# Overlapping the hand-over between the two GNN layers: early x reload, reordered ScalarE and VectorE work on seeds and table splits, and per-unit waits in the first gather

A Trainium2 kernel in raw Bass, reviewed for correctness before it was run.

## The reference

~~~python
import numpy as np
import jax
import jax.numpy as jnp
def _softmax(x, axis=-1):
    return jax.nn.softmax(x, axis=axis)
def _gelu(x):
    return jax.nn.gelu(x, approximate=True)
def _silu(x):
    return jax.nn.silu(x)
def _sigmoid(x):
    return jax.nn.sigmoid(x)
def _layernorm(x, axis=-1, eps=1e-05):
    m = jnp.mean(x, axis=axis, keepdims=True)
    v = jnp.var(x, axis=axis, keepdims=True)
    return (x - m) / jnp.sqrt(v + eps)
def _scatter_add(tgt, idx, src, axis=0):
    return tgt.at[idx].add(src)
def _segment_sum(src, seg, n):
    return jax.ops.segment_sum(src, seg, n)
kernel_name = 'mk_gnn_preln_d2_gnn_r8_0fe3b5'
def setup_inputs(seed: int=0):
    np.random.seed(seed)
    _w = jnp.asarray
    def _rec_inputs():
        import jax
        import jax.numpy as jnp
        _gk = jax.random.key(seed)
        x = -0.0005121 + 1.001 * jax.random.normal(jax.random.fold_in(_gk, 1), (6250, 64), jnp.float32)
        src = jax.random.randint(jax.random.fold_in(_gk, 2), (200000,), 0, 6250, jnp.int32)
        dst = jnp.minimum((6250 * jax.random.uniform(jax.random.fold_in(_gk, 3), (200000,)) ** 2.0).astype(jnp.int32), 49999)
        _o = jnp.argsort(dst, stable=True)
        src = src[_o]
        dst = dst[_o]
        edge_attr_64 = -2.25437e-05 + 0.999858 * jax.random.normal(jax.random.fold_in(_gk, 12), (200000, 64), jnp.float32)
        edge_weight = jax.random.uniform(jax.random.fold_in(_gk, 13), (200000,), jnp.float32, 0.0, 1)
        return (x, src, dst, edge_attr_64, edge_weight)
    x, src, dst, edge_attr_64, edge_weight = _rec_inputs()
    def _L0_gnn_setup():
        import jax, jax.numpy as jnp
        import numpy as np
        N_NODES = 6250
        N_EDGES = 100000
        D_IN = 64
        D_OUT = 64
        key = jax.random.key(seed)
        k_x, k_src, k_dst, k_w, k_b = jax.random.split(key, 5)
        x = jax.random.normal(k_x, (N_NODES, D_IN), dtype=jnp.float32)
        edge_src = jax.random.randint(k_src, (N_EDGES,), 0, N_NODES, dtype=jnp.int64)
        edge_dst = jax.random.randint(k_dst, (N_EDGES,), 0, N_NODES, dtype=jnp.int64)
        edge_w = jnp.ones((N_EDGES,), dtype=jnp.float32)
        W = jax.random.normal(k_w, (D_IN, D_OUT), dtype=jnp.float32) * (1.0 / np.sqrt(D_IN))
        b = jax.random.normal(k_b, (D_OUT,), dtype=jnp.float32) * 0.01
        return {'x': x, 'edge_src': edge_src, 'edge_dst': edge_dst, 'edge_w': edge_w, 'W': W, 'b': b}
    _L0_gnn_all = _L0_gnn_setup()
    _L0_gnn_in = {k: v for k, v in _L0_gnn_all.items() if k in ('W', 'b')}
    del _L0_gnn_all
    def _L1_gnn_setup():
        import jax, jax.numpy as jnp
        import numpy as np
        N_NODES = 12500
        N_EDGES = 125000
        D_NODE = 64
        D_EDGE = 64
        key = jax.random.key(seed)
        ks = jax.random.split(key, 8)
        node_features = jax.random.normal(ks[0], (N_NODES, D_NODE), dtype=jnp.float32)
        edge_features = jax.random.normal(ks[1], (N_EDGES, D_EDGE), dtype=jnp.float32)
        src = jax.random.randint(ks[2], (N_EDGES,), 0, N_NODES)
        tgt = jax.random.randint(ks[3], (N_EDGES,), 0, N_NODES)
        fan_msg = D_NODE + D_EDGE
        W_msg = jax.random.uniform(ks[4], (fan_msg, D_NODE), dtype=jnp.float32, minval=-1.0 / np.sqrt(fan_msg), maxval=1.0 / np.sqrt(fan_msg))
        b_msg = jnp.zeros((D_NODE,), dtype=jnp.float32)
        W_upd = jax.random.uniform(ks[5], (D_NODE, D_NODE), dtype=jnp.float32, minval=-1.0 / np.sqrt(D_NODE), maxval=1.0 / np.sqrt(D_NODE))
        b_upd = jnp.zeros((D_NODE,), dtype=jnp.float32)
        eps = jnp.zeros((1,), dtype=jnp.float32)
        return {'node_features': node_features, 'edge_features': edge_features, 'W_msg': W_msg, 'b_msg': b_msg, 'W_upd': W_upd, 'b_upd': b_upd, 'eps': eps, 'src': src, 'tgt': tgt}
    _L1_gnn_all = _L1_gnn_setup()
    _L1_gnn_in = {k: v for k, v in _L1_gnn_all.items() if k in ('W_msg', 'b_msg', 'W_upd', 'b_upd', 'eps')}
    del _L1_gnn_all
    return {'x': x, 'src': src, 'dst': dst, 'edge_attr_64': edge_attr_64, 'edge_weight': edge_weight, 'L0_gnn_W': _L0_gnn_in['W'], 'L0_gnn_b': _L0_gnn_in['b'], 'L1_gnn_W_msg': _L1_gnn_in['W_msg'], 'L1_gnn_b_msg': _L1_gnn_in['b_msg'], 'L1_gnn_W_upd': _L1_gnn_in['W_upd'], 'L1_gnn_b_upd': _L1_gnn_in['b_upd'], 'L1_gnn_eps': _L1_gnn_in['eps']}
def reference(x, src, dst, edge_attr_64, edge_weight, L0_gnn_W, L0_gnn_b, L1_gnn_W_msg, L1_gnn_b_msg, L1_gnn_W_upd, L1_gnn_b_upd, L1_gnn_eps):
    import jax
    import jax.numpy as jnp
    def _L0_gnn_ref(x, edge_src, edge_dst, edge_w, W, b):
        import jax, jax.numpy as jnp
        import numpy as np
        N_NODES = 6250
        N_EDGES = 100000
        D_IN = 64
        D_OUT = 64
        h = x @ W + b
        msgs = edge_w[:, None] * h[edge_src]
        agg = jax.ops.segment_sum(msgs, edge_dst, num_segments=N_NODES)
        deg = jax.ops.segment_sum(edge_w, edge_dst, num_segments=N_NODES)
        agg = agg / (deg[:, None] + 1e-06)
        return jax.nn.relu(agg)
    def _L1_gnn_ref(node_features, edge_features, W_msg, b_msg, W_upd, b_upd, eps, src, tgt):
        import jax, jax.numpy as jnp
        import numpy as np
        N_NODES = 12500
        N_EDGES = 125000
        D_NODE = 64
        D_EDGE = 64
        src_feats = node_features[src]
        msg_in = jnp.concatenate([src_feats, edge_features], axis=-1)
        messages = jax.nn.gelu(msg_in @ W_msg + b_msg)
        agg = jax.ops.segment_sum(messages, tgt, num_segments=node_features.shape[0])
        h = (1.0 + eps) * node_features + agg
        out = jax.nn.gelu(h @ W_upd + b_upd)
        return out
    h = jnp.maximum(_layernorm(x, axis=-1), 0.0)
    x = x + _L0_gnn_ref(h, src, dst, edge_weight, L0_gnn_W, L0_gnn_b)
    h = jnp.maximum(_layernorm(x, axis=-1), 0.0)
    x = x + _L1_gnn_ref(h, edge_attr_64, L1_gnn_W_msg, L1_gnn_b_msg, L1_gnn_W_upd, L1_gnn_b_upd, L1_gnn_eps, src, dst)
    return x
_drawn_inputs = setup_inputs
def setup_inputs(seed=0):
    import zlib
    import numpy as np
    out = dict(_drawn_inputs(seed))
    spreads = {'L1_gnn_b_msg': (0.0, 0.1), 'L1_gnn_b_upd': (0.0, 0.382)}
    factors = {'edge_weight': 3.58, 'L0_gnn_b': 8.0}
    for name, (base, spread) in spreads.items():
        noise = np.random.default_rng([zlib.crc32(name.encode()), seed]).standard_normal(out[name].shape)
        drawn = base * np.exp(spread * noise) if base else spread * noise
        out[name] = jnp.asarray(drawn.astype(out[name].dtype))
    for name, factor in factors.items():
        out[name] = (out[name] * factor).astype(out[name].dtype)
    return out
~~~

## The kernel before

This version passed the check below.

Parts that the change does not touch are left out, as marked.

~~~python
import concourse.bass as bass
from concourse import mybir
from contextlib import ExitStack
def two_layer_gnn(
    nc: bass.Bass,
    x: bass.AP,
    src: bass.AP,
    dst: bass.AP,
    edge_attr: bass.AP,
    edge_weight: bass.AP,
    W0: bass.AP,
    b0: bass.AP,
    W_msg: bass.AP,
    b_msg: bass.AP,
    W_upd: bass.AP,
    b_upd: bass.AP,
    eps: bass.AP,
    out: bass.AP,
):
    fp32 = mybir.dt.float32
    i32 = mybir.dt.int32
    u16 = mybir.dt.uint16
# ... lines 23 to 25 left out
    ALU = mybir.AluOpType
    ACT = mybir.ActivationFunctionType
    AX = mybir.AxisListType
    N, D = x.shape
    E = src.shape[0]
    P = 128
    NB = -(-N // P)
    FULL = N // P
    TAIL = N - FULL * P
    KB = 7
    UNITS = NB // KB
    assert UNITS * KB == NB and FULL == NB - 1 and TAIL > 0
    KD = KB * D
    FIRST = UNITS // 2 + 1
    J = 8
    G = P * J
    SLOTS = 4
    NG = -(-E // G)
    NG = -(-NG // SLOTS) * SLOTS
    BODIES = NG // SLOTS
    LAST = NG - 1
    assert (NG - 1) * G < E <= NG * G
    TWICE = NG * G - E
    assert TWICE % J == 0
    WIN = 72
    MAXW = -(-N // WIN)
    DA = D + 1
    HALF = (P, NG - P)
    ROWS2 = (HALF[1] - 1) // 16 * 16
    LN_EPS = 1e-5
    DEG_EPS = 1e-6
    JG = J - 1
    EXTRA = ((1, 1), (1, 1))
    YS = 2
    TWOS = BODIES // 2
    assert BODIES % 2 == 1 and not EXTRA[0][YS // 2] == 0
    JP = [[JG - (s % 2 == 1 and EXTRA[layer][s // 2]) for s in range(SLOTS)] for layer in range(2)]
    JPY = [JP[0], [JP[0][s] - (s == YS) for s in range(SLOTS)]]
    GATHERED = [TWOS * (JPY[0][s] + JPY[1][s]) + JPY[0][s] for s in range(SLOTS)]
    SPLIT = 3
    PAIRS = NG // 2
    PE2 = 2 * P
    PE3 = 3 * P
    h0_table = nc.dram_tensor("h0_table", (N, D), fp32, kind="Internal").ap()
    p1_table = nc.dram_tensor("p1_table", (N, D), fp32, kind="Internal").ap()
    last_src = nc.dram_tensor("last_src", (2, KB, NG, P), i16, kind="Internal").ap()
    QB = (KB + 1) // 2
    BANK = 512
    assert QB * P == BANK and KB * DA <= BANK
    CONSTS = 7
    ctx = ExitStack()
    with ctx:
        def sb(name, shape, dt=fp32):
            return ctx.enter_context(nc.sbuf_tensor(name, shape, dt))
        def sem(name):
            return ctx.enter_context(nc.semaphore(name))
# ... lines 82 to 90 left out
        eps_sb = sb("eps_sb", [P, 1])
        scale1 = sb("scale1", [P, 1])
        node_f = sb("node_f", [P, UNITS])
        parts = sb("parts", [P, NB, SPLIT * D], bf16)
# ... lines 95 to 131 left out
        msg = room[:, 2 * J * D:].rearrange("p (i e) -> p i e", i=2)
        hT = room[:, 0:2 * BANK].rearrange("p (i q e) -> p i q e", i=2, q=QB)
        dw = sb("dw", [P, SLOTS, 2, J])
        onehot = sb("onehot", [P, 2, J, WIN])
# ... lines 136 to 147 left out
        ps = ctx.enter_context(nc.psum_tensor("ps", [P, 8, 512], fp32))
# ... lines 149 to 153 left out
        psN = [ps[:, 1 + i, 0:KD] for i in range(2)]
        psH = [ps[:, 5 + i, :].rearrange("p (q e) -> p q e", q=QB) for i in range(2)]
        psP = [ps[:, 7 * i, 0:KD] for i in range(2)]
        psS = ps[:, 7, :]
# ... lines 158 to 188 left out
        s_x1 = sem("x1_ready")
        s_ht = sem("h1_transposed")
        s_htc = sem("h1_T_copied")
        s_seed = sem("sums_seeded")
        s_scale = sem("scale_ready")
        s_cleared = sem("weight_sums_cleared")
        s_last = sem("last_sources_ready")
        s_lastw = sem("last_sources_written")
        s_bc = [[sem(f"src_broadcast{n}_{i}") for i in range(2)] for n in range(2)]
        s_pick = [sem("pick0_ready"), sem("pick1_ready")]
        s_picked = [sem("picked0"), sem("picked1")]
        s_prow = [sem("picked_rows0_ready"), sem("picked_rows1_ready")]
        s_xpicked = [sem("extra0_picked"), sem("extra1_picked")]
        s_xrow = [sem("extra0_rows_ready"), sem("extra1_rows_ready")]
        s_bcy = sem("src_y_broadcast")
        s_ypick = sem("pick_y_ready")
        s_ypicked = sem("y_picked")
        s_yrow = sem("y_rows_ready")
        s_hi = [sem("high_part0"), sem("high_part1")]
        s_rest = [sem("rest_part0"), sem("rest_part1")]
        s_mid = [sem("middle_part0"), sem("middle_part1")]
        s_parts = [sem("parts0_ready"), sem("parts1_ready")]
        s_tab = sem("table1_multiplied")
        s_tabc = sem("table1_copied")
        s_idx = [sem(f"idx_ready{s}") for s in range(SLOTS)]
        s_gat = [sem(f"gathered{s}") for s in range(SLOTS)]
# ... lines 215 to 241 left out
        def unit(t, u):
            return t[:, u * KB:(u + 1) * KB, :]
        def nodes(u):
            return sums_sb[0:D, u * KB * P:(u + 1) * KB * P].rearrange("f (n p) -> f n p", p=P)
        def block_nodes(n):
            return sums_sb[:, n * P:(n + 1) * P]
        @block.sync
        def _(sp):
# ... lines 250 to 256 left out
            def load_edges(to, a, loaded):
# ... lines 258 to 262 left out
                sp.dma_start(to[HALF[1] - 1:HALF[1], 1, :],
                             a[E - G:E].rearrange("(r e) -> r e", e=G)).then_inc(loaded, 16)
            def load_x(u):
                if u < UNITS - 1:
                    sp.dma_start(unit(x_sb, u), blocks(x, u * KB, (u + 1) * KB)).then_inc(s_x[u], 16)
# ... lines 268 to 270 left out
            for u in range(UNITS - 1):
                load_x(u)
            sp.wait_ge(s_pad, 1)
            load_x(UNITS - 1)
            load_edges(src_raw, src, s_src)
            load_edges(dst_raw, dst, s_dst)
# ... lines 277 to 314 left out
            def load_ea(g, s):
                at = E - G if isinstance(g, int) and g == LAST else g * G
                v = edge_attr[bass.ds(at, G), :].rearrange("(p j) d -> p (j d)", j=J)
                sp.dma_start(ea[:, s, :], v).then_inc(s_ea[s], 16)
# ... lines 319 to 324 left out
                v = last_src[0].rearrange("k g e -> k (g e)")[:, bass.ds((c * (2 * SLOTS) + (SLOTS + YS)) * P, P)]
                sp.dma_start(src_y[:, :, 0:P], v.rearrange("(a k) n -> a k n", a=1).to_broadcast([P, KB, P])
                             ).then_inc(s_bcy, 16)
            sp.wait_ge(s_pick[0], 1)
            load_bc(0, 2, 0)
            sp.wait_ge(s_tabw[0], (UNITS + 1) * 16)
            sp.wait_ge(s_parts[0], UNITS)
            load_y(0)
            with sp.Fori(0, TWOS - 1) as c:
                for s in (0, 2):
                    next_bc(0, c * 2, s)
                next_bc(0, c * 2 + 1, 0)
                sp.wait_ge(s_ypick, c + 1)
                load_y(c + 1)
                next_bc(0, c * 2 + 1, 2)
            for s in (0, 2):
                next_bc(0, BODIES - 3, s)
            next_bc(0, BODIES - 2, 0)
            sp.wait_ge(s_pick[0], PAIRS)
            for i in range(2):
                load_bc(1, i, i)
            sp.wait_ge(s_pad, 2)
            for u in range(UNITS):
                load_x(u)
            sp.wait_ge(s_pick[1], 1)
            load_bc(1, 2, 0)
            for u in range(UNITS):
                sp.wait_ge(s_tabc, u + 1)
                store(p1_table, u, s_tabw[1])
            with sp.Fori(0, BODIES - 2) as b:
                for s in range(SLOTS):
                    sp.wait_ge(s_et, b * SLOTS + (s + 1))
                    load_ea((b + 1) * SLOTS + s, s)
                    if s % 2 == 0:
                        next_bc(1, b, s)
            for s in range(SLOTS):
                sp.wait_ge(s_et, (BODIES - 2) * SLOTS + s + 1)
                load_ea((BODIES - 1) * SLOTS + s, s)
                if s == 0:
                    next_bc(1, BODIES - 2, 0)
            for u in range(UNITS):
                sp.wait_ge(s_fin, u + 1)
# ... lines 367 to 369 left out
        def _(pool):
# ... lines 371 to 385 left out
            for layer, table in ((0, h0_table), (1, p1_table)):
                if layer == 1:
                    pool.wait_ge(s_agg, UNITS)
                    nc.gpsimd.memset(sums_sb[D:DA, :], 0.0).then_inc(s_cleared, 1)
                pool.wait_ge(s_tabw[layer], (UNITS + 1) * 16)
                def gathers(turn, tiles):
# ... lines 392 to 402 left out
                if layer == 0:
                    with pool.Fori(0, TWOS) as c:
                        for odd in range(2):
                            gathers(pool.snap(c * 2 + (odd + 1)), JPY[odd])
# ... lines 407 to 412 left out
        def _(act):
            def copy_dw(layer, g, slot):
                if layer == 0:
                    nc.scalar.copy(dw[:, slot, 1, :].unsqueeze(2), w_tab[:, :, bass.ds(g, 1)])
                nc.scalar.copy(dw[:, slot, 0, :].unsqueeze(2), dst_tab[:, :, bass.ds(g, 1)]).then_inc(s_dw[layer], 1)
            def copy_idx(g, s):
                nc.scalar.copy(idx[:, s, :].unsqueeze(2), src_tab[:, :, bass.ds(g, 1)]).then_inc(s_idx[s], 1)
            def square(layer, u):
                act.wait_ge(s_sub[layer], u + 1)
                if u >= 2:
                    act.wait_ge(s_var[layer], u - 1)
                nc.scalar.activation(sq[:, u % 2, :, :], unit(h_sb, u), ACT.Square).then_inc(s_sq[layer], 1)
            def root(layer, u):
                at = slice(u * KB, (u + 1) * KB)
                act.wait_ge(s_var[layer], u + 1)
                nc.scalar.activation(ln_m[:, 2, at], ln_m[:, 1, at], ACT.Sqrt, bias=ln_eps[:, 0:1],
                                     scale=1.0 / D).then_inc(s_std[layer], 1)
            def high(layer, u):
                nc.scalar.copy(unit(parts, u)[:, :, 0:D], unit(h_sb, u)).then_inc(s_hi[layer], 1)
            def middle(layer, u):
                act.wait_ge(s_rest[layer], u + 1)
                nc.scalar.copy(unit(parts, u)[:, :, D:2 * D], sq[:, u % 2, :, :]).then_inc(s_mid[layer], 1)
            def take(first, to, done):
                for half in range(2):
                    r = HALF[half]
                    act.wait_ge(s_tr, first + half + 1)
                    for m in range(2):
                        last = nc.scalar.copy(
                            to[:, 4 * m:4 * m + 4, half * P:half * P + r],
                            psR[half][:, m, :].rearrange("p (j g) -> p j g", g=P)[:, :, 0:r])
                    last.then_inc(done, 1)
            for u in range(UNITS + 1):
                if u < UNITS:
                    square(0, u)
                if u:
                    root(0, u - 1)
            take(0, src_tab, s_srct)
            act.wait_ge(s_srct, 2)
            for s in range(SLOTS):
                copy_idx(s, s)
            for half in range(2):
                r = HALF[half]
                v = src_f[0:r, half, :].rearrange("r (p j) -> r j p", j=J)[:, JG - 1:J, :]
                for k in range(KB):
                    last = nc.scalar.activation(src_last[0:r, half, :, k, :], v, ACT.Copy, bias=-float(k * P))
            last.then_inc(s_last, 1)
            act.wait_ge(s_h[0], UNITS)
            for u in range(UNITS):
                high(0, u)
            take(2, dst_tab, s_dwt)
            for u in range(UNITS):
                middle(0, u)
            take(4, w_tab, s_dwt)
            act.wait_ge(s_tables, 1)
# ... lines 467 to 469 left out
            def hot(layer, b, s):
                act.wait_ge(s_dw[layer], b * SLOTS + (s + 1))
                act.wait_ge(s_done, b * SLOTS + (layer * NG + s + 1))
                for j in range(J):
                    last = nc.scalar.activation(hots[s][:, j, :], iota[:, :], ACT.Abs, scale=-1.0,
                                                bias=dw[:, s, 0, j:j + 1])
                last.then_inc(s_dist[layer], 1)
                act.wait_ge(s_dist[layer], b * SLOTS + (s + 1))
                nc.scalar.activation(hots[s], hots[s], ACT.Relu, scale=-1.0,
                                     bias=1.0).then_inc(s_oh[layer], 1)
            act.wait_ge(s_zero, 1)
            act.wait_ge(s_tabw[0], (UNITS + 1) * 16)
            act.wait_ge(s_parts[0], UNITS)
            def first(c, odd, last_body):
                b = c * 2 + odd
                for s in range(SLOTS):
# ... lines 486 to 493 left out
                    act.wait_ge(s_prow[0], g + 2)
                    if s % 2 and EXTRA[0][s // 2]:
                        act.wait_ge(s_xrow[0], extras(0, b, s // 2))
                    if odd and s == YS:
                        act.wait_ge(s_yrow, c + 2)
                    for j in range(J):
                        last = nc.scalar.activation(wrows[s][:, j, :], rows[:, s, j, :], ACT.Copy,
                                                    scale=dw[:, s, 1, j:j + 1])
                    last.then_inc(s_used[s], 1)
                    act.wait_ge(s_done, g + 3)
                    if last_body and s >= 2:
                        copy_dw(1, s - 2, s - 2)
                    else:
                        copy_dw(0, g + 2, (s + 2) % SLOTS)
            with act.Fori(0, TWOS) as c:
                for odd in range(2):
                    first(c, odd, False)
            first(TWOS, 0, True)
            act.wait_ge(s_scale, 1)
            for u in range(UNITS + 3):
                if u >= 3:
                    v = u - 3
                    act.wait_ge(s_ht, v + 1)
                    if v >= 2:
                        act.wait_ge(s_tab, v - 1)
                    nc.scalar.copy(hT[:, v % 2, 0:QB - 1, :], psH[v % 2][:, 0:QB - 1, :])
                    nc.scalar.copy(hT[0:D, v % 2, QB - 1, :], psH[v % 2][0:D, QB - 1, :]).then_inc(s_htc, 1)
                if u < UNITS:
                    square(1, u)
                if 1 <= u <= UNITS:
                    root(1, u - 1)
                if u >= 3:
                    act.wait_ge(s_htc, v + 1)
                    nc.scalar.activation(nodes(v)[:, 0:KB:2, :], hT[0:D, v % 2, :, :], ACT.Copy,
                                         scale=scale1[0:D, 0:1])
                    nc.scalar.activation(nodes(v)[:, 1:KB:2, :], hT[D:P, v % 2, 0:QB - 1, :], ACT.Copy,
                                         scale=scale1[D:P, 0:1]).then_inc(s_seed, 1)
            act.wait_ge(s_picked[0], NG)
            for u in range(UNITS):
                act.wait_ge(s_tabc, u + 1)
                high(1, u)
                if u:
                    middle(1, u - 1)
            middle(1, UNITS - 1)
            def message(b, s):
                act.wait_ge(s_et, b * SLOTS + (s + 1))
                nc.scalar.copy(eT[:, :], psT[:, :]).then_inc(s_etc, 1)
                hot(1, b, s)
                act.wait_ge(s_used[s], b + (1 + BODIES + 1))
                nc.scalar.activation(msgs[s], pre[:, s % 2, :], ACT.Gelu_apprx_tanh).then_inc(s_msg, 1)
            act.wait_ge(s_tabw[1], (UNITS + 1) * 16)
            act.wait_ge(s_parts[1], UNITS)
            with act.Fori(0, BODIES - 1) as b:
                for s in range(SLOTS):
                    message(b, s)
                    act.wait_ge(s_done, b * SLOTS + (NG + s + 3))
                    copy_dw(1, b * SLOTS + (s + 2), (s + 2) % SLOTS)
                    copy_idx((b + 1) * SLOTS + s, s)
            for s in range(SLOTS):
                message(BODIES - 1, s)
                if s < 2:
                    act.wait_ge(s_done, 2 * NG - SLOTS + s + 3)
# ... lines 556 to 560 left out
        def _(pe):
# ... lines 562 to 581 left out
            turn(dst_f, 0, psR[0])
            pe.wait_ge(s_srct, 2)
            turn(dst_f, 1, psR[1])
            pe.wait_ge(s_rowf, 1)
            nc.tensor.matmul(psS[:, 0:NG], ones_row[:, :], row_f[:, 0, :],
                             start=True, stop=True).then_inc(s_base_ps, 1)
            pe.wait_ge(s_wt, 64)
            for half in range(2):
                pe.wait_ge(s_dwt, half + 1)
                turn(w_raw, half, psR[half])
            def gather(layer, b, s, shift):
                g = b * SLOTS + (s + shift)
                pair = 2 * b + (s + shift) // 2
                at = (s + shift) % 2 * P
                pe.wait_ge(s_pick[layer], pair + 1)
                if shift:
                    pe.wait_ge(s_prow[layer], g)
                for n in range(NB):
                    last = nc.tensor.matmul(psG[(s + shift) % 2], pick[layer][(s + shift) // 2 % 2][:, n, at:at + P],
                                            parts[:, n, :], start=(n == 0), stop=(n == NB - 1))
                last.then_inc(s_picked[layer], 1)
            def extra(layer, i, half):
                for n in range(half * NB // 2, (half + 1) * NB // 2):
                    last = nc.tensor.matmul(psX, pick[layer][i][:, n, PE2:PE3], parts[:, n, :],
                                            start=(n == 0), stop=(n == NB - 1))
                return last
            def next_gathers(layer, b, s):
                i = (s + 1) // 2 % 2
                if s % 2:
                    gather(layer, b, s, 1)
                    if EXTRA[layer][i]:
                        pe.wait_ge(s_xrow[layer], extras(layer, b + (s + 1) // SLOTS, i) - 1)
                        extra(layer, i, 0)
                else:
                    if EXTRA[layer][i]:
                        extra(layer, i, 1).then_inc(s_xpicked[layer], 1)
                    gather(layer, b, s, 1)
            def gather_y(c):
                pe.wait_ge(s_ypick, c + 1)
                pe.wait_ge(s_yrow, c + 1)
                for n in range(NB):
                    last = nc.tensor.matmul(psY, pick_y[:, n, :], parts[:, n, :], start=(n == 0), stop=(n == NB - 1))
                last.then_inc(s_ypicked, 1)
            def product(layer, s, lhs, width, sets, done):
                for j in range(J):
# ... lines 627 to 630 left out
            def window(layer, b, s, lhs, width, sets):
                pe.wait_ge(s_oh[layer], b * SLOTS + (s + 1))
                pe.wait_ge(s_acc[layer], b * SLOTS + (s + 1))
                product(layer, s, lhs, width, sets, s_win)
            def more_flags(b):
                return pe.value_load(row_i[0:1, bass.ds(b * SLOTS, 1), 3], min_val=0, max_val=2 ** SLOTS - 1)
            def more_windows(layer, b, s, lhs, width, sets, more):
                g = b * SLOTS + s
                with pe.If((more & (1 << s)) > 0):
                    count = pe.value_load(row_i[0:1, bass.ds(g, 1), 1], min_val=1, max_val=MAXW)
                    before = pe.value_load(row_i[0:1, bass.ds(g, 1), 2], min_val=0, max_val=MAXW * NG)
                    with pe.Fori(0, count - 1) as i:
                        pe.wait_ge(s_more_oh[layer], before + i + 1)
                        product(layer, s, lhs, width, sets, s_more_win)
            idle = ident[:, :].bitcast(bf16)
            def busy(n):
                for _ in range(n):
                    nc.tensor.matmul(psG[0], idle[:, 0:P], idle[:, 0:SPLIT * D], start=True, stop=True)
            pe.wait_ge(s_parts[0], UNITS)
            pe.wait_ge(s_dwt, 4)
            gather(0, 0, 0, 0)
            if EXTRA[0][0]:
                extra(0, 0, 0)
            pe.wait_ge(s_tables, 1)
            def first(c, odd, last_body):
                b = c * 2 + odd
                for s in range(SLOTS):
                    if not (last_body and s == SLOTS - 1):
                        next_gathers(0, b, s)
                    if odd and s == YS - 2:
                        gather_y(c)
                    if s == 0:
                        more = more_flags(b)
                    if last_body and s == SLOTS - 1:
                        pe.wait_ge(s_prow[0], NG)
                        busy(28)
                    if s % 2:
                        for r in (s - 1, s):
                            pe.wait_ge(s_used[r], b + 2)
                            window(0, b, r, lambda j, r=r: wrows[r][:, j, :], DA, 1)
                        for r in (s - 1, s):
                            more_windows(0, b, r, lambda j, r=r: wrows[r][:, j, :], DA, 1, more)
            with nc.Fori(0, TWOS, engines=(mybir.EngineType.PE,), hint_back_edge=True) as c:
                for odd in range(2):
                    first(c, odd, False)
            first(TWOS, 0, True)
            pe.wait_ge(s_done, NG + SLOTS)
            pe.wait_ge(s_acc[0], NG + 2)
            pe.wait_ge(s_w, 16 * 11)
            def sums_product(u, rows_of, W, width, to):
                for k in range(KB):
                    last = nc.tensor.matmul(to[:, k * width:(k + 1) * width], block_nodes(u * KB + k)[0:rows_of, :], W,
                                            start=True, stop=True)
                return last
            for u in range(UNITS + 4):
                if u < UNITS:
                    if u >= 2:
                        pe.wait_ge(s_x1, u - 1)
                    sums_product(u, DA, W0_sb[:, :], DA, psU[u % 2]).then_inc(s_agg, 1)
                busy(16)
                if 3 <= u < UNITS + 3:
                    v = u - 3
                    pe.wait_ge(s_h[1], v + 1)
                    if v >= 2:
                        pe.wait_ge(s_htc, v - 1)
                    for q in range(QB):
                        w = min(2, KB - 2 * q) * D
                        last = nc.tensor.transpose(psH[v % 2][0:w, q, :],
                                                   unit(h_sb, v)[:, 2 * q:min(2 * q + 2, KB), :].rearrange(
                                                       "p n d -> p (n d)"), ident[:, :])
                    last.then_inc(s_ht, 1)
                if u >= 4:
                    v = u - 4
                    pe.wait_ge(s_htc, v + 1)
                    if v >= 2:
                        pe.wait_ge(s_tabc, v - 1)
                    for q in range(QB):
                        w = min(2, KB - 2 * q) * D
                        last = nc.tensor.matmul(psP[v % 2][:, q * P:q * P + w], hT[0:w, v % 2, q, :],
                                                W1a_sb[0:w, 0:w], start=True, stop=True)
                    last.then_inc(s_tab, 1)
            def edge_transpose(b, s, shift):
                slot = (s + shift) % SLOTS
                g = b * SLOTS + (s + shift)
                pe.wait_ge(s_ea[slot], (b + (s + shift) // SLOTS + 1) * 16)
                if shift:
                    pe.wait_ge(s_etc, g)
                for q in range(J // 2):
                    last = nc.tensor.transpose(psT[:, q * P:(q + 1) * P], ea[:, slot, q * P:(q + 1) * P],
                                               ident[:, :])
                last.then_inc(s_et, 1)
            def edge_product(b, s, shift):
                g = b * SLOTS + (s + shift)
                pe.wait_ge(s_etc, g + 1)
                if shift:
                    pe.wait_ge(s_used[s], b + (1 + BODIES + 1))
                for q in range(J // 2):
                    last = nc.tensor.matmul(psM[:, q * P:(q + 1) * P], eT[:, q * P:(q + 1) * P],
                                            W1b_sb[:, :], start=True, stop=True)
                last.then_inc(s_em, 1)
            pe.wait_ge(s_tabc, UNITS)
            edge_transpose(0, 0, 0)
            pe.wait_ge(s_parts[1], UNITS)
            gather(1, 0, 0, 0)
            if EXTRA[1][0]:
                extra(1, 0, 0)
            edge_product(0, 0, 0)
            def second(b, last_body):
                for s in range(SLOTS):
                    if not (last_body and s == SLOTS - 1):
                        edge_transpose(b, s, 1)
                        if last_body and s == 1:
                            gather(1, b, s, 1)
                        elif not (last_body and s == 2):
                            next_gathers(1, b, s)
                    last_group = last_body and s == SLOTS - 1
                    if last_group:
                        pe.wait_ge(s_prow[1], NG)
                        busy(28)
                    if s % 2:
                        pe.wait_ge(s_msg, b * SLOTS + (s + 1 + 2))
                        for r in (s - 1, s):
                            window(1, b, r, lambda j, r=r: msgs[r][:, j * D:(j + 1) * D], D, 2)
                    if not last_group:
                        edge_product(b, s, 1)
                    if s == 0:
# ... lines 757 to 765 left out
            for u in range(UNITS):
                if u >= 2:
                    pe.wait_ge(s_fin_b, u - 1)
                sums_product(u, P, Wu_sb[:, :], D, psN[u % 2]).then_inc(s_fin_mm, 1)
                busy(5)
        @block.vector
        def _(dve):
# ... lines 773 to 800 left out
            def normed(layer, u):
                dve.wait_ge(s_std[layer], u + 1)
                step(nc.vector.reciprocal(m(3, u), m(2, u)))
                nc.vector.scalar_tensor_tensor(out=unit(h_sb, u), in0=unit(h_sb, u), scalar=0.0,
                                               in1=mb(3, u), op0=ALU.max, op1=ALU.mult).then_inc(s_h[layer], 1)
            def rest(layer, u):
                dve.wait_ge(s_hi[layer], u + 1)
                if u >= 2:
                    dve.wait_ge(s_parts[layer], u - 1)
                nc.vector.tensor_tensor(sq[:, u % 2, :, :], unit(h_sb, u), unit(parts, u)[:, :, 0:D],
                                        ALU.subtract).then_inc(s_rest[layer], 1)
            def low(layer, u):
                dve.wait_ge(s_mid[layer], u + 1)
                nc.vector.tensor_tensor(unit(parts, u)[:, :, 2 * D:3 * D], sq[:, u % 2, :, :],
                                        unit(parts, u)[:, :, D:2 * D], ALU.subtract).then_inc(s_parts[layer], 1)
            for u in range(UNITS + 2):
                if u < UNITS:
# ... lines 818 to 856 left out
            meta(nc.vector.tensor_copy(row_i[:, :, 3], row_f[:, 2, :]))
            rest(0, 0)
            rest(0, 1)
            dve.wait_ge(s_base_ps, 1)
            meta(nc.vector.tensor_copy(base_bc[:, :], psS[:, 0:NG]))
# ... lines 862 to 879 left out
            def next_pick(layer, b, s):
                if s % 2:
                    dve.wait_ge(s_picked[layer], b * SLOTS + (s + 1))
                    dve.wait_ge(s_pick[layer], 2 * b + (s + 3) // 2)
                    sources(layer, (s + 3) // 2 % 2, b + ((s + 3) // 4 + 1))
# ... lines 885 to 887 left out
            def second_pick(layer):
                dve.wait_ge(s_pick[layer], 1)
                sources(layer, 1, 1)
                pick_half(layer, 1, 0)
            def picked_rows(layer, b, s, shift):
                slot = (s + shift) % SLOTS
                dve.wait_ge(s_picked[layer], b * SLOTS + (s + shift + 1))
                nc.vector.tensor_reduce(rows[:, slot, JG, 0:D], psG[slot % 2].rearrange("p (q d) -> p d q", q=SPLIT),
                                        AX.X, ALU.add).then_inc(s_prow[layer], 1)
# ... lines 897 to 908 left out
            def y_rows(c):
                dve.wait_ge(s_ypicked, c + 1)
                nc.vector.tensor_reduce(rows[:, YS, JG - 1, 0:D], psY.rearrange("p (q d) -> p d q", q=SPLIT),
                                        AX.X, ALU.add).then_inc(s_yrow, 1)
# ... lines 913 to 941 left out
            for u in range(UNITS):
                low(0, u)
                if u + 2 < UNITS:
                    rest(0, u + 2)
            dve.wait_ge(s_tr, 6)
            sources(0, 0, 1)
# ... lines 948 to 952 left out
            def first(c, odd, last_body):
                b = c * 2 + odd
                for s in range(SLOTS):
                    if not last_body or s == 0:
                        next_pick(0, b, s)
                    if s == 0:
                        more = more_flags(b)
                    if last_body and s == 0:
                        nc.vector.memset(x_sb[:, FULL, :], 0.0).then_inc(s_pad, 1)
                    if s % 2 == 0:
                        base0 = base_of(b, s)
                    else:
                        base1 = base_of(b, s)
                    if last_body and s == 2:
                        pick_half(1, 0, 1)
                    if not (last_body and s == SLOTS - 1):
                        if s % 2 == 0 and EXTRA[0][s // 2]:
                            extra_rows(0, b, s)
                        picked_rows(0, b, s, 1)
                    if odd and s == YS - 1:
                        y_rows(c)
                    if not odd and not last_body and s % 2:
                        pick_y_part(c, s // 2 * (UNITS // 2), UNITS // 2 if s == 1 else UNITS)
                    if last_body and s == 1:
                        dve.wait_ge(s_picked[0], NG - 2)
                        dve.wait_ge(s_pick[0], PAIRS)
                        sources(1, 0, 1)
                        pick_half(1, 0, 0)
                    if s % 2:
                        sums(0, b, s - 1, DA, base0, more)
                        sums(0, b, s, DA, base1, more)
            with dve.Fori(0, TWOS) as c:
                for odd in range(2):
                    first(c, odd, False)
            first(TWOS, 0, True)
            def residual(u):
                dve.wait_ge(s_agg, u + 1)
# ... lines 990 to 997 left out
                dve.wait_ge(s_x1, u + 1)
            def table_rows(u):
                dve.wait_ge(s_tab, u + 1)
                nc.vector.tensor_tensor(unit(h_sb, u), psP[u % 2].rearrange("p (n d) -> p n d", d=D),
                                        bm_bc[:, :].unsqueeze(1).to_broadcast([P, KB, D]), ALU.add).then_inc(s_tabc, 1)
            dve.wait_ge(s_w, 16 * 11)
            nc.vector.tensor_scalar_add(scale1[:, :], eps_sb[:, :], 1.0).then_inc(s_scale, 1)
            dve.wait_ge(s_scale, 1)
            for u in range(UNITS + 4):
                if u < UNITS:
                    residual(u)
                    centre(1, u)
                if 2 <= u < UNITS + 2:
                    normed(1, u - 2)
                if 1 <= u <= UNITS:
                    variance(1, u - 1)
                if u >= 4:
                    table_rows(u - 4)
            dve.wait_ge(s_seed, UNITS)
            dve.wait_ge(s_cleared, 1)
            rest(1, 0)
            for u in range(UNITS):
                if u + 1 < UNITS:
                    rest(1, u + 1)
                low(1, u)
            dve.wait_ge(s_picked[0], NG)
            second_pick(1)
            def message_sum(b, s, shift, whole=False):
                slot = (s + shift) % SLOTS
                g = b * SLOTS + (s + shift)
                dve.wait_ge(s_em, g + 1)
                dve.wait_ge(s_gat[slot], 16 * GATHERED[slot]
                            + (b + (s + shift) // SLOTS + 1) * (16 * JP[1][slot]) + whole * 16 * (J - JP[1][slot]))
                if not whole:
                    dve.wait_ge(s_prow[1], g + 2)
                    if slot % 2 and EXTRA[1][slot // 2]:
                        dve.wait_ge(s_xrow[1], extras(1, b, slot // 2))
                dve.wait_ge(s_msg, g + 1)
                nc.vector.tensor_tensor(pre[:, slot % 2, :].rearrange("p (j d) -> p j d", d=D),
                                        psM.rearrange("p (j d) -> p j d", d=D), rows[:, slot, :, 0:D],
                                        ALU.add).then_inc(s_used[slot], 1)
            picked_rows(1, 0, 0, 0)
            message_sum(0, 0, 0)
            def second(b, last_body):
                for s in range(SLOTS):
                    if not last_body or s == 0:
                        next_pick(1, b, s)
                    if s == 0:
# ... lines 1046 to 1048 left out
                    else:
                        odd = base_of(b, s)
                    if not (last_body and s == SLOTS - 1):
                        whole = last_body and s == 2
                        if s % 2 == 0 and EXTRA[1][s // 2] and not whole:
                            extra_rows(1, b, s)
                        if not whole:
                            picked_rows(1, b, s, 1)
                        message_sum(b, s, 1, whole)
# ... lines 1058 to 1073 left out
_INS = ["x", "src", "dst", "edge_attr_64", "edge_weight", "L0_gnn_W", "L0_gnn_b", "L1_gnn_W_msg",
        "L1_gnn_b_msg", "L1_gnn_W_upd", "L1_gnn_b_upd", "L1_gnn_eps"]
_OUTS = [((6250, 64), "float32")]
def kernel(**inputs):
# ... lines 1078 to 1083 left out
    for name in _INS:
        a = _np.ascontiguousarray(inputs[name])
        arrays[f"in_{name}_dram"] = a
        args.append(nc.dram_tensor(f"in_{name}_dram", a.shape, _mybir.dt.from_np(a.dtype), kind="ExternalInput").ap())
    for i, (shape, dtype) in enumerate(_OUTS):
        dt = _mybir.dt.from_np(_np.dtype(dtype))
        args.append(nc.dram_tensor(f"out_{i}_dram", shape, dt, kind="ExternalOutput").ap())
# ... lines 1091 to 1095 left out
~~~

## The change

The change shortens the stretch between the two layers. The sync engine reloads six of the seven x units as soon as the last y gather has released the buffer. ScalarE starts splitting the layer-1 table into its three bf16 parts while the last layer-norm units are still in progress, VectorE starts its share in the same loop after `normed(1,6)`, and the seeding of the sums is spread among those steps. TensorE's first gather waits for the parts unit by unit instead of for all seven, and the clock-warming matmuls run only in the trips that also have a sums product.

~~~diff
--- before.py
+++ after.py
@@ -339,14 +339,16 @@
                 next_bc(0, c * 2 + 1, 2)
             for s in (0, 2):
                 next_bc(0, BODIES - 3, s)
             next_bc(0, BODIES - 2, 0)
+            sp.wait_ge(s_ypicked, TWOS)
+            for u in range(UNITS - 1):
+                load_x(u)
             sp.wait_ge(s_pick[0], PAIRS)
             for i in range(2):
                 load_bc(1, i, i)
             sp.wait_ge(s_pad, 2)
-            for u in range(UNITS):
-                load_x(u)
+            load_x(UNITS - 1)
             sp.wait_ge(s_pick[1], 1)
             load_bc(1, 2, 0)
             for u in range(UNITS):
                 sp.wait_ge(s_tabc, u + 1)
@@ -509,33 +511,49 @@
                 for odd in range(2):
                     first(c, odd, False)
             first(TWOS, 0, True)
             act.wait_ge(s_scale, 1)
-            for u in range(UNITS + 3):
+            def copy_hT(v):
+                act.wait_ge(s_ht, v + 1)
+                if v >= 2:
+                    act.wait_ge(s_tab, v - 1)
+                nc.scalar.copy(hT[:, v % 2, 0:QB - 1, :], psH[v % 2][:, 0:QB - 1, :])
+                nc.scalar.copy(hT[0:D, v % 2, QB - 1, :], psH[v % 2][0:D, QB - 1, :]).then_inc(s_htc, 1)
+            def seed(v):
+                act.wait_ge(s_htc, v + 1)
+                nc.scalar.activation(nodes(v)[:, 0:KB:2, :], hT[0:D, v % 2, :, :], ACT.Copy,
+                                     scale=scale1[0:D, 0:1])
+                nc.scalar.activation(nodes(v)[:, 1:KB:2, :], hT[D:P, v % 2, 0:QB - 1, :], ACT.Copy,
+                                     scale=scale1[D:P, 0:1]).then_inc(s_seed, 1)
+            def high_of(u):
+                act.wait_ge(s_tabc, u + 1)
+                high(1, u)
+            act.wait_ge(s_picked[0], NG)
+            for u in range(UNITS):
                 if u >= 3:
-                    v = u - 3
-                    act.wait_ge(s_ht, v + 1)
-                    if v >= 2:
-                        act.wait_ge(s_tab, v - 1)
-                    nc.scalar.copy(hT[:, v % 2, 0:QB - 1, :], psH[v % 2][:, 0:QB - 1, :])
-                    nc.scalar.copy(hT[0:D, v % 2, QB - 1, :], psH[v % 2][0:D, QB - 1, :]).then_inc(s_htc, 1)
-                if u < UNITS:
-                    square(1, u)
-                if 1 <= u <= UNITS:
+                    copy_hT(u - 3)
+                if u >= UNITS - 2:
+                    high_of(u - (UNITS - 2))
+                square(1, u)
+                if u:
                     root(1, u - 1)
                 if u >= 3:
-                    act.wait_ge(s_htc, v + 1)
-                    nc.scalar.activation(nodes(v)[:, 0:KB:2, :], hT[0:D, v % 2, :, :], ACT.Copy,
-                                         scale=scale1[0:D, 0:1])
-                    nc.scalar.activation(nodes(v)[:, 1:KB:2, :], hT[D:P, v % 2, 0:QB - 1, :], ACT.Copy,
-                                         scale=scale1[D:P, 0:1]).then_inc(s_seed, 1)
-            act.wait_ge(s_picked[0], NG)
-            for u in range(UNITS):
-                act.wait_ge(s_tabc, u + 1)
-                high(1, u)
-                if u:
-                    middle(1, u - 1)
-            middle(1, UNITS - 1)
+                    seed(u - 3)
+            copy_hT(UNITS - 3)
+            root(1, UNITS - 1)
+            copy_hT(UNITS - 2)
+            seed(UNITS - 3)
+            copy_hT(UNITS - 1)
+            middle(1, 0)
+            middle(1, 1)
+            high_of(2)
+            high_of(3)
+            seed(UNITS - 2)
+            for u in range(2, UNITS):
+                middle(1, u)
+                if u + 2 < UNITS:
+                    high_of(u + 2)
+            seed(UNITS - 1)
             def message(b, s):
                 act.wait_ge(s_et, b * SLOTS + (s + 1))
                 nc.scalar.copy(eT[:, :], psT[:, :]).then_inc(s_etc, 1)
                 hot(1, b, s)
@@ -596,8 +614,10 @@
                 pe.wait_ge(s_pick[layer], pair + 1)
                 if shift:
                     pe.wait_ge(s_prow[layer], g)
                 for n in range(NB):
+                    if not shift and n % KB == 0:
+                        pe.wait_ge(s_parts[layer], n // KB + 1)
                     last = nc.tensor.matmul(psG[(s + shift) % 2], pick[layer][(s + shift) // 2 % 2][:, n, at:at + P],
                                             parts[:, n, :], start=(n == 0), stop=(n == NB - 1))
                 last.then_inc(s_picked[layer], 1)
             def extra(layer, i, half):
@@ -645,9 +665,8 @@
             idle = ident[:, :].bitcast(bf16)
             def busy(n):
                 for _ in range(n):
                     nc.tensor.matmul(psG[0], idle[:, 0:P], idle[:, 0:SPLIT * D], start=True, stop=True)
-            pe.wait_ge(s_parts[0], UNITS)
             pe.wait_ge(s_dwt, 4)
             gather(0, 0, 0, 0)
             if EXTRA[0][0]:
                 extra(0, 0, 0)
@@ -686,9 +705,9 @@
                 if u < UNITS:
                     if u >= 2:
                         pe.wait_ge(s_x1, u - 1)
                     sums_product(u, DA, W0_sb[:, :], DA, psU[u % 2]).then_inc(s_agg, 1)
-                busy(16)
+                    busy(16)
                 if 3 <= u < UNITS + 3:
                     v = u - 3
                     pe.wait_ge(s_h[1], v + 1)
                     if v >= 2:
@@ -729,9 +748,8 @@
                                             W1b_sb[:, :], start=True, stop=True)
                 last.then_inc(s_em, 1)
             pe.wait_ge(s_tabc, UNITS)
             edge_transpose(0, 0, 0)
-            pe.wait_ge(s_parts[1], UNITS)
             gather(1, 0, 0, 0)
             if EXTRA[1][0]:
                 extra(1, 0, 0)
             edge_product(0, 0, 0)
@@ -1012,15 +1030,21 @@
                 if 1 <= u <= UNITS:
                     variance(1, u - 1)
                 if u >= 4:
                     table_rows(u - 4)
-            dve.wait_ge(s_seed, UNITS)
-            dve.wait_ge(s_cleared, 1)
-            rest(1, 0)
-            for u in range(UNITS):
+                if u == UNITS + 1:
+                    rest(1, 0)
+                    rest(1, 1)
+                if u == UNITS + 2:
+                    low(1, 0)
+            low(1, 1)
+            rest(1, 2)
+            for u in range(2, UNITS):
                 if u + 1 < UNITS:
                     rest(1, u + 1)
                 low(1, u)
+            dve.wait_ge(s_seed, UNITS)
+            dve.wait_ge(s_cleared, 1)
             dve.wait_ge(s_picked[0], NG)
             second_pick(1)
             def message_sum(b, s, shift, whole=False):
                 slot = (s + shift) % SLOTS
~~~

## The check

The check is the build for the chip, then a run in the instruction-level simulator with its race detector on. The run must end, and the outputs must be finite and agree with the reference within bounds. The ways it can end:

A. it passes
B. a data race: two accesses to the same memory (SBUF, PSUM or DRAM) that nothing orders, a PSUM bank conflict among them
C. a semaphore race: a wait that different increments can meet, or an increment or clear that is not ordered with a wait and can change what the wait sees
D. deadlock or hang: instructions wait on each other for ever, whether the build finds the cycle, the simulator stops, or the run times out
E. NaN or inf turns up in an output or on the way
F. wrong values: finite, but they differ from the reference by more than the check allows
G. a read of memory that was never written or still holds another tile's data, or an access out of bounds
H. the build refuses the kernel: no space, an operand or instruction that the hardware rules do not allow, or a check of the builder such as low-precision accumulation
I. the chip stops the program with an error

## The review, before the run

Sizes: NB = 49, KB = UNITS = 7, NG = 196, BODIES = 49, TWOS = 24, PAIRS = 98.

**Early x reload.** The size of `x_sb` (49·64 fp32) equals that of a bf16 `pick_y` (49·128), and the new wait implies the two share memory. The aliasing lines are not shown. `gather_y(c)` runs once per c = 0..23, so `s_ypicked` ends at exactly 24 = TWOS. VectorE's last `pick_y_part` precedes that gather through `s_ypick`. The pad memset touches only block 48, in unit 6, and `load_x(UNITS - 1)` still waits for `s_pad` 2. The last `load_y` is issued before the new wait, and that wait needs nothing SP issues later. Safe.

**`parts` overwritten earlier.** `high(1, 0)` now runs inside the norm loop, but `act.wait_ge(s_picked[0], NG)` has moved ahead of it. Gathers count 1 + 195 = 196. The last `extra` and `gather_y` precede the last gather on PE. Safe.

**`sq` shared by squares and rests.** `rest(1,0)` and `rest(1,1)` come at VectorE trip 8, after `normed(1,6)`. That step waits for `root(1,6)`, which waits for `variance(1,6)`. The last square is unit 6, so both halves are free. `rest(1,u)` for u ≥ 2 still waits for `s_parts` u−1, and each `low` waits for its `s_mid`. Safe.

**Deadlock.**
- ScalarE's order after the loop is hT4, root6, hT5, seed4, hT6, mid0, mid1, high2, high3, seed5, mid2, high4, mid3, high5, mid4, high6, mid5, mid6, seed6.
- `high_of(0)` at trip 5 needs `table_rows(0)` from VectorE trip 4. That needs only hT0, square 3 and root 2, all from ScalarE trip 3.
- `high_of(1)` at trip 6 needs `table_rows(1)` from VectorE trip 5, which needs hT1, square 4 and root 3. All are earlier.
- `copy_hT(6)` needs `s_ht` 7, hence `normed(1,6)` and root6, and `s_tab` 5, hence hT4. Both precede it.
- `low(1,0)` at VectorE trip 9 needs mid0, which follows hT6. hT6 needs only VectorE up to `normed` in trip 8.
- `rest(1,4)` needs high4, issued after mid2, which needs rest2. The remaining units repeat this pattern. No cycle.

**`hT` double buffer, the least trusted place.** `copy_hT(v)` overwrites the half read by `seed(v-2)`. Program order is right: seed3 precedes hT5, and seed4 precedes hT6. PE's read is covered by `act.wait_ge(s_tab, v - 1)`. Formerly ScalarE also passed an `s_htc` wait between the seed and the overwrite. Now seed4 is directly followed by hT6, and neither `s_ht` 7 nor `s_tab` 5 implies that seed4 has finished. This is a write after a read on one in-order engine. The Trainium skill's VectorE page measures the stale case only for a read after a write, and that case here keeps `act.wait_ge(s_htc, v + 1)`. It fails only if the detector demands a semaphore for this case too. VectorE's own `s_parts` wait in `rest` leaves some doubt.

**Moved `s_seed` and `s_cleared` waits.** `rest` and `low` do not touch `sums_sb` or `hT`. Both waits still precede `second_pick(1)`, `message_sum` and the first layer-1 sums. `seed(v)` still follows PE's read of the same nodes through `s_agg`, `s_h` and `s_ht`.

**First gather.** Only the two calls with `shift` 0 take the new waits, n = 0, 7, …, 42 for `s_parts` 1..7. `extra` follows the full gather. For layer 0, VectorE's parts precede its first pick. No other PE write falls inside the accumulation group.

**PSUM.** Before `gather(1,0,0,0)`, PE has waited for `s_htc` 7 and `s_tabc` 7, so the `psH` and `psP` reads are over. The remaining overlapped work is in SBUF. Fewer `busy` matmuls only remove writes.

**Numerics and shapes.** The same instructions run on the same operands. All seven highs, middles, lows and seeds occur once, in order.

Chances: A 71%, B 17%, C 2%, D 4%, E 1%, F 2%, G 1%, H 1%, I 1%.

Forecast: A

## The result

The version failed with a data race.

~~~text
RaceCondition: Single-core race (core 0)
WRITE(room) without proper synchronization with prior op READ(room) which is Activation instruction #4010, but this WRITE is only synchronized with Activation instructions through #4009.
Prior Instruction I-1549 : ACT Activation wait:S[h1_T_copied]>=4 out=[dt.float32@sums_sb_set+2688:[[6322, 64], [256, 4], [1, 128]]] in=[dt.float32@room_set+512:[[2048, 64], [1, 512]], 0, dt.float32@scale1_set:[[1, 64], [1, 1]], 0] func=ActivationFunctionType.Copy 
Current Instruction I-1559 : ACT TensorCopy wait:S[table1_multiplied]>=4 out=[dt.float32@room_set+512:[[2048, 128], [1, 384]]] in=[dt.float32@ps_set+3072:[[4096, 128], [1, 384]]] 
~~~

## The repair

A later version passed the same check. Against the failing version:

~~~diff
--- before.py
+++ after.py
@@ -510,18 +510,19 @@
             with act.Fori(0, TWOS) as c:
                 for odd in range(2):
                     first(c, odd, False)
             first(TWOS, 0, True)
             act.wait_ge(s_scale, 1)
             def copy_hT(v):
                 act.wait_ge(s_ht, v + 1)
                 if v >= 2:
                     act.wait_ge(s_tab, v - 1)
+                    act.wait_ge(s_seed, v - 1)
                 nc.scalar.copy(hT[:, v % 2, 0:QB - 1, :], psH[v % 2][:, 0:QB - 1, :])
                 nc.scalar.copy(hT[0:D, v % 2, QB - 1, :], psH[v % 2][0:D, QB - 1, :]).then_inc(s_htc, 1)
             def seed(v):
                 act.wait_ge(s_htc, v + 1)
                 nc.scalar.activation(nodes(v)[:, 0:KB:2, :], hT[0:D, v % 2, :, :], ACT.Copy,
                                      scale=scale1[0:D, 0:1])
                 nc.scalar.activation(nodes(v)[:, 1:KB:2, :], hT[D:P, v % 2, 0:QB - 1, :], ACT.Copy,
                                      scale=scale1[D:P, 0:1]).then_inc(s_seed, 1)
             def high_of(u):
@@ -674,23 +675,23 @@
             def first(c, odd, last_body):
                 b = c * 2 + odd
                 for s in range(SLOTS):
                     if not (last_body and s == SLOTS - 1):
                         next_gathers(0, b, s)
                     if odd and s == YS - 2:
                         gather_y(c)
                     if s == 0:
                         more = more_flags(b)
-                    if last_body and s == SLOTS - 1:
-                        pe.wait_ge(s_prow[0], NG)
-                        busy(28)
                     if s % 2:
                         for r in (s - 1, s):
+                            if last_body and r == SLOTS - 1:
+                                pe.wait_ge(s_prow[0], NG)
+                                busy(28)
                             pe.wait_ge(s_used[r], b + 2)
                             window(0, b, r, lambda j, r=r: wrows[r][:, j, :], DA, 1)
                         for r in (s - 1, s):
                             more_windows(0, b, r, lambda j, r=r: wrows[r][:, j, :], DA, 1, more)
             with nc.Fori(0, TWOS, engines=(mybir.EngineType.PE,), hint_back_edge=True) as c:
                 for odd in range(2):
                     first(c, odd, False)
             first(TWOS, 0, True)
             pe.wait_ge(s_done, NG + SLOTS)
~~~

## Which parts matter

Each of these was run through the same check:

- only the part of the repair at lines 519 to 519 (from `nc.scalar.copy(hT[:, v % 2, 0:QB - 1, :], psH[v % 2][:, 0:QB - 1, :])`) of the failing version: passed the check
- only the part of the repair at lines 683 to 688 (from `if last_body and s == SLOTS - 1:`) of the failing version: failed with a data race, as before

## Why

The fault is a write after a read on ScalarE. `copy_hT(v)` reuses the half of `hT` that `seed(v - 2)` reads, and in the new tail no wait orders the two for v = 5 and v = 6.

**The two instructions.** The prior one has `wait:S[h1_T_copied]>=4`, which is v + 1 = 4, so v = 3. Its output offset 2688 is 3·7·128, the start of `nodes(3)`. It is the first activation of `seed(3)` and reads `hT[0:D, 1, :, :]` at `room_set+512`. The current one has `wait:S[table1_multiplied]>=4`, which is v - 1 = 4, so v = 5. Its input offset 3072 is bank 6, `psH[1]`. It is the first copy of `copy_hT(5)` and writes `room_set+512`, the same half.

**What orders them.** ScalarE issues `copy_hT(3)`, `high_of(1)`, `square(1, 6)`, `root(1, 5)`, `seed(3)`, `copy_hT(4)`, `root(1, 6)`, `copy_hT(5)`, `seed(4)`. The waits passed before the write reach back as follows:
- `s_ht` ≥ 6 comes from transpose 5, which waits for `s_h[1]` ≥ 6. That is `normed(1, 5)`, which waits for `s_std` ≥ 6, the increment of `root(1, 5)`.
- `s_tab` ≥ 4 comes from product 3, which waits for `s_htc` ≥ 4, the increment of `copy_hT(3)`.
- `root(1, 6)` waits for `s_var` ≥ 7. `variance(1, 6)` follows `normed(1, 5)` on VectorE and so reaches `root(1, 5)` again, no further.

So the latest ScalarE instruction known to be finished is `root(1, 5)`, directly before `seed(3)`. That fits `#4010` against `through #4009`.

**Why the earlier version passed.** There, trip 7 ran `copy_hT`'s work for v = 4 and then `act.wait_ge(s_htc, v + 1)` for the seed of v = 4, before trip 8 overwrote with v = 5. That wait for 5 was met by a ScalarE copy issued after `seed(3)`, so it proved `seed(3)` complete as well. The change puts `copy_hT(UNITS - 2)` ahead of `seed(UNITS - 3)`, so this wait now comes too late.

The overwrites for v = 2 and 3, still inside the loop, and for v = 4, directly after it, keep the old order and the proof. `copy_hT(6)` after `seed(4)` is exposed in the same way: `s_ht` 7 reaches `root(1, 6)` and `s_tab` 5 reaches `copy_hT(4)`, both before `seed(4)`. The tool's message names only the first pair.

**The repair.** The added `act.wait_ge(s_seed, v - 1)` stands under `if v >= 2:`. `s_seed` rises once per `seed`, on its second activation, so v - 1 increments mean that `seed(0)` to `seed(v - 2)` are done. `copy_hT(5)` waits for 4, which includes `seed(3)`. `copy_hT(6)` waits for 5, which includes `seed(4)`. Each of those seeds stands earlier in ScalarE's order, so the wait cannot block for ever. It creates a real order, so it is a cure and does not merely silence the check. The run with this part alone passed.

The second part moves `pe.wait_ge(s_prow[0], NG)` and `busy(28)` in layer 0's last body. It touches neither `hT` nor `room`, and alone it failed with the race as before. It has nothing to do with the fault.

Moving `copy_hT(5)` and `copy_hT(6)` back behind the next seed's `s_htc` wait should also satisfy the detector (not run).

## On a chip

Nothing shown proves harm on a chip. The Trainium skill's PSUM page calls ScalarE's queue strict FIFO, and its VectorE page measures stale data only where a read follows a write on one engine, while here a write follows a read. For `seed(3)` and `copy_hT(5)` several ScalarE instructions also lie between, so damage to that pair looks unlikely. `seed(4)` and `copy_hT(6)` stand directly next to each other, and no page states that this order is safe without a semaphore.

## The review in hindsight

The review named the cause and chose another letter. It called the `hT` double buffer the least trusted place, saw that the old `s_htc` wait between seed and overwrite was gone, and gave B 17%.

The statements "Program order is right: seed3 precedes hT5, and seed4 precedes hT6" and "It fails only if the detector demands a semaphore for this case too." are both true. The step that went wrong is the weight put on the first: the review judged it likely that one in-order engine needs no semaphore for a write after a read. The skill's silence on that case was taken as support.

The code pointed the other way. `rest` has `dve.wait_ge(s_parts[layer], u - 1)`, a VectorE wait on VectorE's own `low`, before it overwrites the `sq` half that `low` read. The review mentions this line and sets it aside as "some doubt". The earlier version, moreover, had a covering wait before every `hT` overwrite, so its pass gave no evidence that the wait could be dropped.

The review also worked out only the pair `seed4` and `hT6`. Following `s_ht` 6 back to `root(1, 5)` would have shown `seed(3)` against `copy_hT(5)` as the first uncovered pair. Its other checks, on deadlock, `sq`, `parts` and the early reload, agree with the repaired version passing.

## What to carry to other kernels

When instructions on one engine are reordered, list the waits that used to stand between each read of a buffer and its next overwrite, waits on the engine's own semaphores included. A wait written for one hazard can be the only proof for another, as `s_htc` was here, and it is lost when the overwrite moves ahead of it. For the race detector, program order on ScalarE or VectorE does not order a compute instruction's write after an earlier compute instruction's read, so follow each remaining semaphore back to the latest instruction it proves complete. Here a wait on the reader's own completion count, placed before the overwrite, restored the order.
